# A change to a kernel

A Trainium2 kernel in raw Bass. Each change is traced through the code before it is run; then its result is given, and at the end why.

## The inputs

From the reference program:

~~~python
kernel_name = 'mk_gnn_preln_d4_gnn_r64_845fe5'
~~~

The reference program's inputs, by name, type and shape:

~~~text
x: float32 [100000, 32]
src: int32 [25000]
dst: int32 [25000]
edge_attr_32: float32 [25000, 32]
edge_attr_4: float32 [25000, 4]
edge_type_8: int32 [25000]
L0_gnn_W_l_in: float32 [64, 32]
L0_gnn_b_l_in: float32 [64]
L0_gnn_W_r_in: float32 [64, 32]
L0_gnn_W_l_out: float32 [32, 64]
L0_gnn_b_l_out: float32 [32]
L0_gnn_W_r_out: float32 [32, 64]
L1_gnn_W1: float32 [32, 128]
L1_gnn_b1: float32 [128]
L1_gnn_W2: float32 [128, 128]
L1_gnn_b2: float32 [128]
L1_gnn_W3: float32 [128, 32]
L1_gnn_b3: float32 [32]
L2_gnn_lin0_w: float32 [32, 32]
L2_gnn_lin0_b: float32 [32]
L2_gnn_en1_w: float32 [128, 32]
L2_gnn_en1_b: float32 [128]
L2_gnn_en2_w: float32 [1024, 128]
L2_gnn_en2_b: float32 [1024]
L2_gnn_conv_bias: float32 [32]
L2_gnn_gru_wih: float32 [96, 32]
L2_gnn_gru_whh: float32 [96, 32]
L2_gnn_gru_bih: float32 [96]
L2_gnn_gru_bhh: float32 [96]
L3_gnn_W1: float32 [8, 4, 32, 32]
L3_gnn_b1: float32 [8, 4, 32]
L3_gnn_W2: float32 [8, 4, 32, 32]
L3_gnn_b2: float32 [8, 4, 32]
~~~

## The kernel

This version passes the check below. Parts that the changes do not touch are left out, as marked.

~~~python
from contextlib import ExitStack
import numpy as np
import concourse.bass as bass
from concourse import mybir
P = 128
W = 512
Q = W // P
T = 4
D = 32
H0 = 64
H1 = 128
R = 8
# ... lines 13 to 22 left out
SPACES = (0, 1)
S_, D_ = SPACES
MATS = ["ident", "center", "next_quarter", "prev_quarter"] + [f"spread{t}" for t in range(T)] + ["member_mean"]
WEIGHTS = (["l0_l0", "l0_l1", "l0_r0", "l0_r1", "l0_ol0", "l0_ol1", "l0_or0", "l0_or1"]
           + [f"w1_{t}" for t in range(T)] + ["w2"] + [f"w3_{t}" for t in range(T)]
           + ["lin0", "ir", "iz", "in", "hr", "hz", "hn", "en2b", "rel_b0", "rel_b1"])
BIASES = ["b_in", "b_out", "b1", "b2", "b3", "lin0_b", "en1_b", "conv_b", "ir", "iz", "in", "hr", "hz", "hn",
          "zero", "eps", "one", "two", "r", "z", "nr", "nz", "nn"]
NB_LOADED = BIASES.index("r")
SIGNALS = ("head xb ln_c ln_relu ln_sq ln_v ln_s ln_sd ln_r0 ln_a ln_b ln_y ln_r ln_t ln agg l0a l0b l0ra l0rb l0x l0y g c1a c1b c5r lin hn hs m gr gz ghn "
           "gin r z rh npre n u1 u2 mt hrm pr rd mf scan q_head q1 q1r qd q2 q3 q4 q5 q6 q7 "
           "b1 b1r bd bk bm b3 b3t b4 tab_end carry tab_sum tab_t tab_rm zz zt ztc rg rgm oh ob obt obc th "
           "of ot oc l0x_mm deg_sd deg_r ends_row ends_sd ends_r ends_bc ends_t ends_d scattered ehp eh wep weo").split()
SHARED = dict(
    b1="q1", b1r="q1r", bd="qd", bk="q2", bm="q3", b3="q4", b3t="q5", b4="q6",
    ends_row="q1", ends_sd="q1r", ends_r="qd", ends_bc="q2", ends_t="q3", ends_d="q4", deg_sd="q5", deg_r="q6",
    ehp="q1", eh="q1r", wep="q5", weo="q6",
    m="q_head", gin="qd", npre="q2", u1="q3", u2="q4",
    agg="q1", l0a="q2", l0b="qd", l0ra="q_head", l0rb="g", l0x="hs", l0x_mm="c1a", l0y="q3",
    c1b="q5", scattered="q1", zz="q5", zt="q6", ztc="q7", rg="q1", rgm="q1r", pr="q6", oh="c5r", ob="c1a", obt="hs", obc="g", th="lin",
    tab_sum="q1", tab_t="q1r", tab_rm="q7", tab_end="c1a", carry="lin")
LOADS = "ld_gs ld_gd ld_g4 ld_x ld_d ld_w ld_ea ld_n".split()
STORES = "st_x st_tab st_tab4 st_we st_out st_d".split()
CHAINS = 4
RING = 4
def shape_matrices():
    m = {"ident": np.eye(P), "center": np.eye(P) - np.kron(np.eye(T), np.full((D, D), 1.0 / D))}
    m["member_mean"] = np.zeros((P, P))
    m["member_mean"][:, 0:T] = np.kron(np.eye(T), np.full((D, 1), 1.0 / D))
    m["next_quarter"] = np.eye(P, k=D)
    m["prev_quarter"] = np.eye(P, k=-D)
    for t in range(T):
        s = np.zeros((P, P))
        s[t * D, :] = 1.0
        m[f"spread{t}"] = s
    return np.stack([m[k] for k in MATS], 1).astype(np.float32)
class Pass:
    def __init__(self, before, uses):
        self.base, self.uses = dict(before), {}
        for (kind, u), use in uses.items():
            self.use(before, kind, u, *use)
    def use(self, before, kind, u, per, blocks):
        key = (SHARED.get(kind, kind), u)
        assert key not in self.uses, (kind, u)
        self.base[key], self.uses[key] = before.get(key, 0), (per, blocks)
        before[key] = self.base[key] + per * blocks
    def n(self, kind, u, i, sub=0):
        key = (SHARED.get(kind, kind), u)
        return i * self.uses[key][0] + (self.base[key] + sub)
    def last(self, kind, u):
        key = (SHARED.get(kind, kind), u)
        per, blocks = self.uses[key]
        return self.base[key] + per * blocks - 1
def halves(n):
    return ((n + 1) // 2, n // 2)
# ... lines 78 to 81 left out
def plan(EB, NP):
    before = {}
    out = {}
    def add(name, both="", s="", d="", times={}, blocks=(EB, EB), wide=False, gather=True, alternate=""):
        uses = {}
        for u, more in ((S_, s), (D_, d)):
            for k in (both + " " + more).split():
                uses[k, u] = (times.get(k, 1), blocks[u])
        for k in alternate.split():
            for par in (0, 1):
                uses[k, par] = (2, EB) if wide else (1, halves(EB)[par])
        out[name] = Pass(before, uses)
    K16 = {"pr": TILES, "rd": TILES}
    KR = {"zz": Q, "zt": Q, "ztc": Q, "rg": 2 * Q, "rgm": 2 * Q, "rd": 2 * Q}
    Q4 = {k: T for k in "q_head q1 q1r qd q2 q3 q4 q5 q6 q7".split()}
    tab = "tab_sum tab_t tab_rm st_tab"
    def alternate_only(name, kinds, per=1):
        for k in kinds.split():
            for par in (0, 1):
                out[name].use(before, k, par, per, halves(EB)[par])
    def add_tab(name):
        add(name, s="tab_end carry", blocks=(1, 1))
        alternate_only(name, tab)
    def ring(p):
# ... lines 106 to 112 stand in the diff
    add("P0", "head xb st_x" + LN, s="scan")
    add("WE", "ehp eh wep weo", s="ld_ea", times={"ehp": 2, "eh": 2, "wep": 2 * Q, "weo": 2 * Q})
    add_tab("T0")
    add("P1", "head st_x ld_x agg l0a l0b l0ra l0rb l0x l0x_mm", s="l0y scan", alternate="ld_gs ld_gd")
    add_tab("T1")
    add("P2", "head xb st_x ld_x ld_d g" + LN, s="scan", alternate="ld_gs ld_gd")
    add_tab("T2")
    add("P3", "head ld_d c1a g", alternate="ld_gs ld_gd")
    n4 = tuple(T * h for h in halves(EB))
# ... lines 122 to 145 left out
def gnn_kernel(nc, ins, out):
    GE = ins["edge_attr_T"].shape[1]
    EC = GE // T
    EB = EC // W
# ... lines 150 to 156 left out
    def dram(name, shape, dt=F32):
        return nc.dram_tensor(name, shape, dt, kind="Internal").ap()
    table = dram("table", (1 + EC, P))
    table4 = dram("table4", (1 + EC, T, P))
    last_of = dram("last_of", (NODES, 2))
# ... lines 162 to 168 stand in the diff
        one = lambda name: ctx.enter_context(nc.semaphore(name))
        def sems(names, n=2):
            return {k: [ctx.enter_context(nc.semaphore(f"{k}{u}")) for u in range(n)] for k in names}
        sig = {k: [None, None] for k in SIGNALS}
        for k in SIGNALS:
            for u in (0, 1):
                if k not in SHARED and (k, u) in used:
                    sig[k][u] = one(f"{k}{u}")
        for k, other in SHARED.items():
            sig[k] = sig[other]
        dma = sems([k for k in LOADS + STORES if k not in ("ld_w", "st_we", "ld_n", "st_out")])
        dma["ld_g0"] = sems(["ld_g0"], 4)["ld_g0"]
        dma.update(sems(["ld_w", "st_we"], RING))
        dma.update(sems(["ld_n", "st_out"], CHAINS))
        s_const, s_idx, s_bd, s_start, s_slot, s_settled = one("s_const"), one("s_idx"), one("s_blockdiag"), one("s_start"), one("s_slot"), one("s_settled")
        s_set, s_pset, s_aset = one("s_set_dve"), one("s_set_pe"), one("s_set_act")
        s_table, s_nodes, s_scat, s_own, s_end4 = one("s_table"), one("s_nodes"), one("s_scat"), one("s_own"), one("s_end4")
# ... lines 186 to 188 left out
        first = sb("first", [P, EC], BF16)
        scan = sb("scan", [P, EC + 1])
        h = [sb(f"h{u}", [P, EC]) for u in SPACES]
        G = [[sb(f"gathered{k}{u}", [P, W])[:] for u in SPACES] for k in (0, 1)]
        w = [[sb(f"w{k}{u}", [P, W]) for u in SPACES] for k in range(5)]
        xb = [sb(f"x_block{u}", [P, W]) for u in SPACES]
        db = [sb(f"d_block{u}", [P, W]) for u in SPACES]
        blocks4 = sb("blocks4", [P, T, W])
        hb = [blocks4[:, u, :] for u in SPACES]
        hn = [blocks4[:, 2 + u, :] for u in SPACES]
# ... lines 199 to 205 stand in the diff
        Z = [ring[2][:, k * W:k * W + W] for k in (0, 1)]
        ZT = [ring[3][:, k * W:k * W + W] for k in (0, 1)]
        mats = sb("mats", [P, len(MATS), P])
        wts = sb("wts", [P, len(WEIGHTS), P])
        bias = sb("bias", [P, len(BIASES)])
# ... lines 211 to 230 left out
        ps = ctx.enter_context(nc.psum_tensor("ps", [P, 8, W], F32))
        pA, pB, pC, pD = ([ps[:, 4 * u + k, :] for u in SPACES] for k in range(4))
# ... lines 233 to 247 left out
            def n(self, q, kind, i, sub=0):
                return q.n(kind, self.u, i, 2 * sub + self.turn)
# ... lines 250 to 255 left out
            def n(self, q, kind, i, sub=0):
                return q.n(kind, self.u, i, sub)
        chains = [Chain(c) for c in range(CHAINS)]
        space = [Space(u) for u in SPACES]
        one_col = lambda name: bias[:, BIASES.index(name):BIASES.index(name) + 1]
        mat = {k: mats[:, i, :] for i, k in enumerate(MATS)}
        wt = {k: wts[:, i, :] for i, k in enumerate(WEIGHTS)}
        def settle(eng):
            eng.sem_inc(s_settled, 1)
        def ready(eng, kind, u, n):
            eng.wait_ge(sig[kind][u], n + 1 + CREDIT)
            if eng is nc.sync or eng is nc.gpsimd:
                settle(eng)
        def spent(eng, kind, u, n, depth=1):
            eng.wait_ge(sig[kind][u], n + 1 - depth + CREDIT)
            if eng is nc.sync or eng is nc.gpsimd:
                settle(eng)
        def landed(eng, kind, u, n):
            eng.wait_ge(dma[kind][u], 16 * (n + 1) if isinstance(n, int) else (n + 1) * 16)
            if eng is nc.sync or eng is nc.gpsimd:
                settle(eng)
        def stored(eng, kind, u, n):
            eng.wait_ge(dma[kind][u], 16 * (n + 1) if isinstance(n, int) else (n + 1) * 16)
            if eng is nc.sync or eng is nc.gpsimd:
                settle(eng)
        def sweep(eng, blocks, body):
            if blocks >= 2:
                with eng.Fori(0, blocks // 2) as j:
                    for par in (0, 1):
# ... lines 285 to 290 stand in the diff
            start()
            sweep(eng, EB - 1, lambda i, par, j: body(i, par, j, *ahead(par, j)))
            last(EB - 1, (EB - 1) % 2, (EB - 1) // 2)
        def col(i):
            return bass.ts(i, W)
        def blk(t, i):
            return t[:, bass.ts(i, W)]
# ... lines 298 to 300 left out
        def pass_over(eng, name):
            for u in SPACES:
                if end_of[name][u]:
                    ready(eng, end_of[name][u], u, p_[name].last(end_of[name][u], u))
        block = ctx.enter_context(nc.Block())
        @block.sync
        def _(sp):
            for kind in SIGNALS:
                for u in (0, 1):
                    if kind not in SHARED and sig[kind][u]:
# ... lines 311 to 317 stand in the diff
                part = slice(t * D, t * D + D)
                sp.dma_start(h[0][part, :].bitcast(I32), ins["dst_fm"][t:t + 1, :].to_broadcast([D, EC])).then_inc(s_bd, 16)
                sp.dma_start(h[1][part, :].bitcast(I32), ins["dst_before_fm"][t:t + 1, :].to_broadcast([D, EC])).then_inc(s_bd, 16)
            for dst, name in ((mats, "mats"), (bias[:, 0:NB_LOADED], "biases"), (wts, "weights"), (en1, "en1"), (en2, "en2"),
# ... lines 322 to 326 left out
            sp.wait_ge(s_set, 1)
            sp.dma_start(last_of.rearrange("(p n) two -> p (n two)", p=P), scan[:, 0:NODES * 2 // P]).then_inc(s_start, 16)
            sp.dma_start(table[0:1, :], scan[0:1, 0:P]).then_inc(s_start, 16)
# ... lines 330 to 340 stand in the diff
            def d_rows(name, i, par, j):
                q = p_[name]
                spent(sp, "head", D_, q.n("head", D_, i), 2)
                sp.dma_start(G[par][D_].rearrange("p (q f) -> p q f", q=Q),
                             table[bass.ds(i * W + 1, W), :].rearrange("(q p) f -> p q f", p=P)
                             ).then_inc(dma["ld_gd"][par], 16)
            def gru_io(name):
                def tiles(i, par, j):
                    edge_matrices(p_[name], i)
                def body(i, par, j, par1, j1):
                    d_rows(name, i + 1, par1, j1)
                    tiles(i, par, j)
                sweep_ahead(sp, lambda: d_rows(name, 0, 0, 0), body, tiles)
            def edge_matrices(q, i):
                for k in range(TILES):
                    spent(sp, "rd", S_, q.n("rd", S_, i, k), RING)
                    sp.dma_start(ring[k % RING][:], net[bass.ds(i * TILES + k, 1), :, :].rearrange("a p f -> p (a f)")
                                 ).then_inc(dma["ld_w"][k % RING], 16)
            def pass_io(name, x_load=(), x_store=(), x_kind="xb", d_load=(), rows=True, tiles=False):
                q = p_[name]
                def body(i, par, j):
                    if rows:
                        d_rows(name, i, par, j)
                    for u in x_load:
# ... lines 365 to 367 left out
                        sp.dma_start(xb[u][:], x_sp[u, :, col(i)]).then_inc(dma["ld_x"][u], 16)
                    for u in d_load:
                        spent(sp, end_of[name][u], u, q.n(end_of[name][u], u, i))
                        sp.dma_start(db[u][:], d_sp[u, :, col(i)]).then_inc(dma["ld_d"][u], 16)
                    for u in x_store:
                        ready(sp, x_kind, u, q.n(x_kind, u, i))
                        sp.dma_start(x_sp[u, :, col(i)], xb[u][:]).then_inc(dma["st_x"][u], 16)
# ... lines 375 to 380 left out
            def body(i, par, j):
                ready(sp, "deg_r", par, q.n("deg_r", par, j))
                sp.dma_start(d_sp[D_, :, col(i)], w[1][par][:]).then_inc(dma["st_d"][par], 16)
            sweep(sp, EB, body)
            q2 = p_["ENDS"]
            def body(i, par, j):
                ready(sp, "ends_d", par, q2.n("ends_d", par, j))
                sp.dma_start(d_sp[S_, :, col(i)], w[1][par][:]).then_inc(dma["st_d"][par], 16)
# ... lines 389 to 392 left out
            def body(i, par, j, q=q, q2=q2):
                for u in (0, 1):
                    spent(sp, "ehp", u, q2.n("ehp", u, i, 0))
                sp.dma_start(attr_in, ins["edge_attr_T"].rearrange("d (t e) -> d t e", t=T)[:, :, col(i)]
                             ).then_inc(dma["ld_ea"][0], 16)
                for u in SPACES:
                    ready(sp, "xb", u, q.n("xb", u, i))
                    sp.dma_start(x_sp[u, :, col(i)], xb[u][:]).then_inc(dma["st_x"][u], 16)
                for t in range(T):
                    for k in range(Q):
                        b, k2 = k % 2, k // 2
                        ready(sp, "weo", b, q2.n("weo", b, i, 2 * t + k2))
                        sp.dma_start(net[bass.ds(i * TILES + (k * T + t), 1), :, :].rearrange("a p f -> p (a f)"),
                                     ring[2 * b + k2]).then_inc(dma["st_we"][2 * b + k2], 16)
            sweep(sp, EB, body)
            for u in SPACES:
                stored(sp, "st_x", u, q.last("st_x", u) + 1)
            for k in range(RING):
                stored(sp, "st_we", k, EB * TILES // RING)
# ... lines 412 to 414 left out
            pass_io("P2", x_load=SPACES, x_store=SPACES, d_load=SPACES)
            tables("T2")
            pass_io("P3", d_load=SPACES)
# ... lines 418 to 430 stand in the diff
            q = p_["P4"]
            def body(i, par, j):
                for u in SPACES:
                    spent(sp, "g", u, q.n("g", u, i))
                    sp.dma_start(db[u][:], d_sp[u, :, col(i)]).then_inc(dma["ld_d"][u], 16)
                for t in range(T):
                    spent(sp, "q_head", D_, q.n("q_head", D_, i, t), 2)
                    sp.dma_start(G[t % 2][D_].rearrange("p (q f) -> p q f", q=Q),
                                 table4[bass.ds(i * W + 1, W), t, :].rearrange("(q p) f -> p q f", p=P)
                                 ).then_inc(dma["ld_gd"][t % 2], 16)
# ... lines 441 to 453 left out
            with sp.Fori(0, NP) as i:
                for c, b in enumerate(chains):
                    spent(sp, "head", b.u, b.n(q, "head", i), 2)
                    sp.dma_start(b.g.rearrange("p (q f) -> p q f", q=Q),
                                 ins["x"][bass.ds((i * CHAINS + c) * W, W), :].rearrange("(p q) f -> p q f", q=Q)
                                 ).then_inc(dma["ld_n"][c], 16)
                for c, b in enumerate(chains):
                    ready(sp, "oc", b.u, b.n(q, "oc", i))
                    sp.dma_start(out[bass.ds((i * CHAINS + c) * W, W), :].rearrange("(p q) f -> p q f", q=Q),
                                 b.out.rearrange("p (q f) -> p q f", q=Q)).then_inc(dma["st_out"][c], 16)
# ... lines 464 to 468 left out
        def _(pool):
# ... lines 470 to 495 left out
            def body(i, par, j):
                spent(pool, "ends_row", par, q2.n("ends_row", par, j))
                spent(pool, "ends_sd", par, q2.n("ends_sd", par, j))
                fetch(i, idx["src"], slot[par], last_of, lambda k: pair_slot[par][:, k, :], s_tg[par], slots[0], 1, 0)
# ... lines 500 to 503 left out
            q3 = p_["P0"]
            x_rows = ins["x"].rearrange("r (t f) -> (r t) f", t=T)
            def body(i, par, j):
                for u, name in ((S_, "src"), (D_, "dst")):
                    spent(pool, "head", u, q3.n("head", u, i), 2)
                    fetch(i, idx[name], (slot if u == S_ else slot_d)[par], x_rows,
                          lambda k: G[par][u][:, k * D:k * D + D], dma["ld_g0"][2 * u + par], slots[0], 2, u)
# ... lines 511 to 515 left out
                def body(i, par, j):
                    spent(pool, "head", S_, q.n("head", S_, i), 2)
                    fetch(i, idx["row"], slot[par], table.rearrange("r (t f) -> (r t) f", t=T),
                          lambda k: G[par][S_][:, k * D:k * D + D], dma["ld_gs"][par], slots[0], 1, 0)
# ... lines 520 to 523 left out
            q4 = p_["P4"]
# ... lines 525 to 541 left out
            q5 = p_["P13"]
# ... lines 543 to 558 left out
        def _(pe):
            mm = nc.tensor.matmul
            def turn(dst, src):
                for k in range(Q):
                    last = nc.tensor.transpose(dst[:, k * P:k * P + P], src[:, k * P:k * P + P], mat["ident"])
                return last
# ... lines 565 to 567 left out
            def variances(q, b, i, sub=0):
                ready(pe, "ln_sq", b.u, b.n(q, "ln_sq", i, sub))
                for k in range(Q):
                    last = mm(b.small[:, k * T:k * T + T], b.w[0][:, k * P:k * P + P], member_mean, start=True, stop=True)
# ... lines 572 to 599 left out
            def edge_messages(q, i):
# ... lines 601 to 603 left out
                for k in range(Q):
                    last = mm(pC[S_][:, k * P:k * P + P], msg_rows[:, k * P:k * P + P], mat["ident"],
                              start=False, stop=(k == Q - 1))
                last.then_inc(sig["mf"][S_], 1)
            def relation_messages(q, i, kind, layer):
# ... lines 609 to 611 left out
                for g in range(Q + 1):
# ... lines 613 to 618 left out
                    if g:
                        ready(pe, "ztc", S_, q.n("ztc", S_, i, g - 1))
                        for half, bank in enumerate((pD, pA)):
                            spent(pe, "rgm", S_, q.n("rgm", S_, i, 2 * (g - 1) + half), 2)
                            for t in (0, 1):
                                at = (2 * half + t) * P
                                last = mm(bank[S_][:, t * D * R:(t + 1) * D * R], ZT[(g - 1) % 2][:, at:at + P],
# ... lines 626 to 630 left out
                for k in range(Q):
                    last = mm(pA[S_][:, k * P:k * P + P], msg_rows[:, k * P:k * P + P], mat["ident"],
# ... lines 633 to 639 left out
                def body(i, par, j):
                    ready(pe, "tab_sum", par, q.n("tab_sum", par, j))
                    spent(pe, "tab_rm", par, q.n("tab_rm", par, j))
                    turn(pD[par], tab_in[par]).then_inc(sig["tab_t"][par], 1)
# ... lines 644 to 655 left out
            def body(i, par, j):
                ready(pe, "ends_bc", par, q.n("ends_bc", par, j))
                spent(pe, "ends_d", par, q.n("ends_d", par, j))
                turn(pA[par], w[0][par]).then_inc(sig["ends_t"][par], 1)
# ... lines 660 to 663 left out
            def body(i, par, j, q=q, q2=p_["WE"]):
# ... lines 665 to 674 left out
                def hidden(t):
                    mm(pA[t % 2], en1[:], attr_in[:, t, :], start=True, stop=True).then_inc(sig["ehp"][t % 2], 1)
                hidden(0)
                for t in range(T):
# ... lines 679 to 681 left out
                    for k in range(Q):
# ... lines 683 to 686 left out
                        mm(pC[b], lhs, en2[:, W:2 * W], start=True, stop=True).then_inc(sig["wep"][b], 1)
# ... lines 688 to 690 left out
            def sage(q, u, i, state, messages):
                for k, (dst, kind) in enumerate(((pB, "l0a"), (pC, "l0b"))):
                    mm(dst[u], wt[f"l0_l{k}"], w[0][u][:], start=True, stop=False)
                    mm(dst[u], wt[f"l0_r{k}"], state, start=False, stop=True).then_inc(sig[kind][u], 1)
                ready(pe, "l0ra", u, q.n("l0ra", u, i))
                ready(pe, "l0rb", u, q.n("l0rb", u, i))
                if messages:
                    mm(pA[u], wt["l0_ol0"], w[1][u][:], start=True, stop=False)
                    mm(pA[u], wt["l0_ol1"], w[2][u][:], start=False, stop=True).then_inc(sig["l0y"][u], 1)
                mm(pD[u], wt["l0_or0"], w[1][u][:], start=True, stop=False)
                mm(pD[u], wt["l0_or1"], w[2][u][:], start=False, stop=True).then_inc(sig["l0x_mm"][u], 1)
            def body(i, par, j, q=q):
                for u in SPACES:
                    head(q, u, i, par, j, ("ld_gs", "ld_gd")[u], end_of["P1"][u])
                for u in SPACES:
                    ready(pe, "agg", u, q.n("agg", u, i))
                    sage(q, u, i, blk(h[u], i), u == S_)
# ... lines 708 to 710 left out
            def body(i, par, j, q=q):
                for u in SPACES:
                    head(q, u, i, par, j, ("ld_gs", "ld_gd")[u], end_of["P2"][u])
                layer_norm(q, space, i)
# ... lines 715 to 717 left out
            def body(i, par, j, q=q):
                for u in SPACES:
                    head(q, u, i, par, j, ("ld_gs", "ld_gd")[u], end_of["P3"][u])
            sweep(pe, EB, body)
# ... lines 722 to 728 stand in the diff
                    mm(pB[par], mat[f"spread{t}"], db[par][:], start=True, stop=True
# ... lines 730 to 764 stand in the diff
            def body(i, par, j, q=q):
                for u in SPACES:
                    head(q, u, i, par, j, ("ld_gs", "ld_gd")[u], end_of["P5"][u])
                layer_norm(q, space, i)
                for u in SPACES:
                    ready(pe, "ln", u, q.n("ln", u, i))
                    mm(pD[u], wt["lin0"], hb[u], start=True, stop=True).then_inc(sig["lin"][u], 1)
                edge_messages(q, i)
            sweep(pe, EB, body)
            tables("T5", "P5")
            for k, name in enumerate(GRU_PASSES):
# ... lines 776 to 784 left out
                def messages(i, par, j, q=q):
# ... lines 786 to 788 left out
                    for k in range(Q):
                        last = mm(pC[S_][:, k * P:k * P + P], sum_rows[par][:, k * P:k * P + P], mat["ident"],
                                  start=False, stop=(k == Q - 1))
                    last.then_inc(sig["mf"][S_], 1)
                def body(i, par, j, par1, j1):
                    step(i + 1, par1, j1)
                    messages(i, par, j)
# ... lines 796 to 798 left out
            def body(i, par, j, q=q):
                for u in SPACES:
                    head(q, u, i, par, j, ("ld_gs", "ld_gd")[u], end_of["P11"][u])
                    gru(q, u, i, blk(h[u], i))
                layer_norm(q, space[:1], i)
                relation_messages(q, i, "ln", 0)
# ... lines 805 to 807 left out
            def body(i, par, j, q=q):
                head(q, S_, i, par, j, "ld_gs", "scan")
                relation_messages(q, i, "th", 1)
# ... lines 811 to 815 left out
            with pe.Fori(0, NP) as i:
# ... lines 817 to 831 left out
                for t in range(T):
# ... lines 833 to 836 left out
                    for b in chains:
                        ready(pe, "q1r", b.u, b.n(q, "q1r", i, t))
                        mm(b.a, wt["w2"], b.w[1], start=True, stop=True).then_inc(sig["q5"][b.u], 1)
                    for b in chains:
                        ready(pe, "q6", b.u, b.n(q, "q6", i, t))
                        mm(b.b, wt[f"w3_{t}"], b.w[2], start=(t == 0), stop=(t == T - 1)).then_inc(sig["q7"][b.u], 1)
                layer_norm(q, chains, i, 2)
                for b in chains:
                    ready(pe, "ln", b.u, b.n(q, "ln", i, 2))
                    mm(b.a, wt["lin0"], b.h, start=True, stop=True).then_inc(sig["lin"][b.u], 1)
                for k in range(STEPS):
                    for b in chains:
                        ready(pe, "hn", b.u, b.n(q, "hn", i, k))
                        mm(b.a, wt["hr"], b.new, start=True, stop=True).then_inc(sig["gr"][b.u], 1)
                        mm(b.b, wt["hz"], b.new, start=True, stop=True).then_inc(sig["gz"][b.u], 1)
                    for b in chains:
                        ready(pe, "r", b.u, b.n(q, "r", i, k))
                        mm(b.a, wt["hn"], b.new, start=True, stop=True).then_inc(sig["ghn"][b.u], 1)
                for b in chains:
                    ready(pe, "of", b.u, b.n(q, "of", i))
                    turn(b.a, b.w[0]).then_inc(sig["ot"][b.u], 1)
            q = p_["P13"]
            def body(i, par, j, q=q):
                head(q, D_, i, par, j, "ld_gd", "oc")
                ready(pe, "of", D_, q.n("of", D_, i))
                turn(pB[D_], w[0][D_]).then_inc(sig["ot"][D_], 1)
            sweep(pe, EB, body)
        @block.scalar
        def _(act):
            f = nc.scalar.activation
            def layer_norm(q, bs, i, sub=0):
                for b in bs:
                    ready(act, "ln_c", b.u, b.n(q, "ln_c", i, sub))
                    f(b.w[0], b.centred, ACT.Square).then_inc(sig["ln_sq"][b.u], 1)
                    f(b.w[1], b.centred, ACT.Relu).then_inc(sig["ln_relu"][b.u], 1)
                for b in bs:
                    ready(act, "ln_s", b.u, b.n(q, "ln_s", i, sub))
# ... lines 874 to 884 stand in the diff
                    f(dst[u][:], src[u], ACT.Relu, bias=one_col("b_in")).then_inc(sig[out_kind][u], 1)
            def gru(q, u, i):
                ready(act, "gr", u, q.n("gr", u, i))
                f(w[1][u][:], pB[u], ACT.Sigmoid, bias=one_col("r")).then_inc(sig["r"][u], 1)
                ready(act, "gz", u, q.n("gz", u, i))
                f(w[2][u][:], pC[u], ACT.Sigmoid, bias=one_col("z")).then_inc(sig["z"][u], 1)
            def gru_new(q, u, i):
                ready(act, "npre", u, q.n("npre", u, i))
                f(w[1][u][:], w[4][u][:], ACT.Tanh, bias=one_col("in")).then_inc(sig["n"][u], 1)
            def rows(q, i):
                ready(act, "mt", S_, q.n("mt", S_, i))
                f(h_rows[:], pB[S_], ACT.Copy).then_inc(sig["hrm"][S_], 1)
            def relation(q, i):
                rows(q, i)
                ready(act, "obt", S_, q.n("obt", S_, i))
                f(w[1][S_][:], pC[S_], ACT.Copy).then_inc(sig["obc"][S_], 1)
                for g in range(Q):
                    ready(act, "zt", S_, q.n("zt", S_, i, g))
                    spent(act, "rg", S_, q.n("rg", S_, i, 2 * g), 3)
                    f(ZT[g % 2], (pB, pC)[g % 2][S_], ACT.Copy).then_inc(sig["ztc"][S_], 1)
            act.wait_ge(s_const, 16 * 10)
            q = p_["T_setup"]
            def body(i, par, j, q=q):
                ready(act, "tab_sum", par, q.n("tab_sum", par, j))
                spent(act, "deg_r", par, q.n("deg_r", par, j))
                f(w[0][par][:], tab_in[par][:], ACT.Sqrt, bias=one_col("two")).then_inc(sig["deg_sd"][par], 1)
                ready(act, "tab_t", par, q.n("tab_t", par, j))
                f(ends[:, bass.ds(i * TILES, TILES), 1:2],
                  pD[par].rearrange("p (k f) -> p k f", f=D)[:, :, 0:1], ACT.Identity, bias=one_col("one")
                  ).then_inc(sig["tab_rm"][par], 1)
            sweep(act, EB, body)
            q = p_["ENDS"]
            def body(i, par, j, q=q):
                act.wait_ge(s_tg[par], (j + 1) * (16 * TILES))
                spent(act, "ends_bc", par, q.n("ends_bc", par, j))
                f(deg_small[par][:].rearrange("p (k a) -> p k a", a=1), pair_slot[par][:, :, 1:2], ACT.Sqrt, bias=one_col("one")
                  ).then_inc(sig["ends_sd"][par], 1)
                ready(act, "ends_t", par, q.n("ends_t", par, j))
                stored(act, "st_d", par, q.n("st_d", par, j))
                f(w[1][par][:], pA[par], ACT.Copy).then_inc(sig["ends_d"][par], 1)
# ... lines 925 to 928 left out
            def body(i, par, j, q=q, q2=p_["WE"]):
                for u in SPACES:
                    ready(act, "head", u, q.n("head", u, i))
                    stored(act, "st_x", u, q.n("st_x", u, i))
                    f(xb[u][:], pA[u], ACT.Copy).then_inc(sig["xb"][u], 1)
                layer_norm(q, space, i)
                def hidden(t):
                    ready(act, "ehp", t % 2, q2.n("ehp", t % 2, i, t // 2))
                    f(w[0][t % 2][:], pA[t % 2], ACT.Relu, bias=one_col("en1_b")).then_inc(sig["eh"][t % 2], 1)
                hidden(0)
                for t in range(T):
                    if t + 1 < T:
                        hidden(t + 1)
                    for k in (0, 2):
                        ready(act, "wep", 0, q2.n("wep", 0, i, 2 * t + k // 2))
                        stored(act, "st_we", k // 2, i * T + t)
                        f(ring[k // 2], ps[:, 1:3, :].rearrange("p a f -> p (a f)"), ACT.Copy).then_inc(sig["weo"][0], 1)
# ... lines 946 to 948 left out
            def body(i, par, j, q=q):
                for u in SPACES:
                    ready(act, "head", u, q.n("head", u, i))
                    f(w[0][u][:], pA[u], ACT.Copy).then_inc(sig["agg"][u], 1)
                for u in SPACES:
                    sage(q, u, i)
# ... lines 955 to 957 left out
            def body(i, par, j, q=q):
                layer_norm(q, space, i)
            sweep(act, EB, body)
# ... lines 961 to 984 stand in the diff
            def body(i, par, j, q=q):
                for u in SPACES:
                    ready(act, "c1b", u, q.n("c1b", u, i))
                    f(w[2][u][:], w[1][u][:], ACT.Relu, bias=one_col("b3")).then_inc(sig["c5r"][u], 1)
                layer_norm(q, space, i)
                for u in SPACES:
                    ready(act, "lin", u, q.n("lin", u, i))
                    f(hn[u], pD[u], ACT.Relu, bias=one_col("lin0_b")).then_inc(sig["hn"][u], 1)
                rows(q, i)
            sweep(act, EB, body)
            tables("T5")
            def gru_pass(q, more):
                def body(i, par, j):
                    for u in SPACES:
                        ready(act, "head", u, q.n("head", u, i))
                        f(w[0][u][:], pA[u], ACT.Relu, bias=one_col("conv_b")).then_inc(sig["m"][u], 1)
                        gru(q, u, i)
                    for u in SPACES:
                        gru_new(q, u, i)
                    more(i, par, j)
                sweep(act, EB, body)
            for k, name in enumerate(GRU_PASSES):
                def new_rows(i, par, j, q=p_[name]):
                    ready(act, "mt", S_, q.n("mt", S_, i))
                    spent(act, "pr", S_, q.n("pr", S_, i), TILES + 1)
                    f(state_rows[par][:], pB[S_], ACT.Copy).then_inc(sig["hrm"][S_], 1)
# ... lines 1011 to 1018 left out
            def body(i, par, j, q=q):
                ready(act, "head", S_, q.n("head", S_, i))
                f(hb[S_], pA[S_], ACT.Tanh).then_inc(sig["th"][S_], 1)
                relation(q, i)
# ... lines 1023 to 1066 left out
            def body(i, par, j, q=q):
                ready(act, "ot", D_, q.n("ot", D_, i))
                spent(act, "scattered", D_, q.n("scattered", D_, i))
                f(db[D_][:], pB[D_], ACT.Copy).then_inc(sig["oc"][D_], 1)
            sweep(act, EB, body)
        @block.vector
        def _(dve):
# ... lines 1074 to 1232 left out
            for t in range(T):
                last = v.tensor_copy(spread_bf[:, t, :], mat[f"spread{t}"])
# ... lines 1235 to 1269 left out
            def body(i, par, j, q=q):
                for u in SPACES:
                    landed(dve, "ld_x", u, q.n("ld_x", u, i))
                    sage(q, u, i, 0, "l0x")
                ready(dve, "l0y", S_, q.n("l0y", S_, i))
                run_sums(q, i, pA[S_])
# ... lines 1276 to 1278 left out
            def body(i, par, j, q=q):
# ... lines 1280 to 1284 left out
                for u in SPACES:
                    ready(dve, "ln", u, q.n("ln", u, i))
                    landed(dve, "ld_d", u, q.n("ld_d", u, i))
                    v.tensor_tensor(blk(h[u], i), hb[u], db[u][:], ALU.mult).then_inc(sig["g"][u], 1)
# ... lines 1289 to 1293 left out
            def body(i, par, j, q=q):
                for u in SPACES:
                    ready(dve, "head", u, q.n("head", u, i))
                    v.tensor_tensor(w[0][u][:], blk(h[u], i), pA[u], ALU.add).then_inc(sig["c1a"][u], 1)
                for u in SPACES:
                    ready(dve, "c1a", u, q.n("c1a", u, i))
                    landed(dve, "ld_d", u, q.n("ld_d", u, i))
                    v.tensor_tensor(blk(h[u], i), w[0][u][:], db[u][:], ALU.mult).then_inc(sig["g"][u], 1)
# ... lines 1302 to 1304 left out
            for t in range(T):
                def body(i, par, j, t=t, q=q):
                    off = t * halves(EB)[par]
                    ready(dve, "b1r", par, q.n("b1r", par, j, off))
                    ready(dve, "bd", par, q.n("bd", par, j, off))
                    v.tensor_tensor(w[2][par][:], w[1][par][:], pB[par], ALU.mult).then_inc(sig["bm"][par], 1)
# ... lines 1311 to 1313 left out
                    v.tensor_tensor_scan(w[3][par][:], pC[par], w[2][par][:], carry[:], ALU.mult, ALU.add
                                         ).then_inc(sig["b3"][par], 1)
                    ready(dve, "b3", par, q.n("b3", par, j, off))
# ... lines 1317 to 1319 left out
            def body(i, par, j, q=q):
                for t in range(T):
                    for u in SPACES:
# ... lines 1323 to 1333 stand in the diff
                    ready(dve, "q7", u, q.n("q7", u, i, T - 1))
                    v.tensor_tensor(blk(h[u], i), pD[u], db[u][:], ALU.mult).then_inc(sig["g"][u], 1)
                ready(dve, "g", S_, q.n("g", S_, i))
                run_sums(q, i, blk(h[S_], i))
# ... lines 1338 to 1340 left out
            def body(i, par, j, q=q):
                for u in SPACES:
                    ready(dve, "head", u, q.n("head", u, i))
                    v.tensor_tensor(w[0][u][:], blk(h[u], i), pA[u], ALU.add).then_inc(sig["c1a"][u], 1)
                for u in SPACES:
                    ready(dve, "c1a", u, q.n("c1a", u, i))
                    landed(dve, "ld_d", u, q.n("ld_d", u, i))
                    v.tensor_tensor(w[1][u][:], w[0][u][:], db[u][:], ALU.mult).then_inc(sig["c1b"][u], 1)
# ... lines 1349 to 1353 left out
                for u in SPACES:
                    ready(dve, "hn", u, q.n("hn", u, i))
                    settle(dve)
                    v.tensor_copy(blk(h[u], i), hn[u]).then_inc(sig["hs"][u], 1)
# ... lines 1358 to 1360 left out
            for k, name in enumerate(GRU_PASSES):
                q = p_[name]
                def own_state(q, i):
                    ready(dve, "hn", S_, q.n("hn", S_, i))
                    settle(dve)
                    v.tensor_copy(blk(h[S_], i), hn[S_]).then_inc(sig["hs"][S_], 1)
# ... lines 1367 to 1375 left out
                def body(i, par, j, par1, j1, q=q):
                    edge_tiles(q, i, state_rows[par], sum_rows[par], stages(q, i + 1))
                def last(i, par, j, q=q):
                    edge_tiles(q, i, state_rows[par], sum_rows[par], {})
# ... lines 1380 to 1396 left out
            def body(i, par, j, q=q):
                relation_messages(q, i)
# ... lines 1399 to 1429 left out
            def body(i, par, j, q=q):
                ready(dve, "head", D_, q.n("head", D_, i))
                landed(dve, "ld_x", D_, q.n("ld_x", D_, i))
                v.tensor_tensor(w[0][D_][:], xb[D_][:], pA[D_], ALU.add).then_inc(sig["of"][D_], 1)
            sweep(dve, EB, body)
def kernel(**inputs):
# ... lines 1436 to 1443 left out
    EB = -(-edges // (W * T))
    NR, EC = NP * CHAINS * W, EB * W
# ... lines 1446 to 1454 left out
    before = _np.concatenate([_np.full((1,), -1, dst.dtype), dst[:-1]])
    after = _np.concatenate([dst[1:], _np.full((1,), -1, dst.dtype)])
    def quarters(v):
        return _np.ascontiguousarray(v.reshape(T, EC))
    def four(m, rows, cols, r_step=None, c_step=None, ts=range(T)):
# ... lines 1460 to 1516 left out
~~~

## The check

Each version is built for the chip and then run in the instruction-level simulator with its race detector on. The run must end, and the outputs must be finite and agree with the reference within bounds. A version can fail by a data race, a semaphore race, a deadlock, NaN or inf, wrong values, a read of memory that it has not written, or a refusal by the build. The simulator fills memory that was never written with NaN and refuses most reads of bytes that still belong to an earlier tile.

## Change 1, to the kernel above

~~~diff
--- before.py
+++ after.py
@@ -106,7 +106,7 @@
         for slot in range(RING):
             p.use(before, "ld_w", slot, TILES // RING, EB)
     add_tab("T_setup")
-    before["st_tab", 0] = before["st_tab", 1] = 0
+    before["st_tab", 0] = before["st_tab", 1] = 1
     alternate_only("T_setup", "deg_sd deg_r st_d")
     add("ENDS")
     alternate_only("ENDS", "ends_row ends_sd ends_r ends_bc ends_t ends_d st_d")
@@ -162,7 +162,7 @@
     x_sp = dram("x_sp", (2, P, EC))
     d_sp = dram("d_sp", (2, P, EC))
     net = dram("net", (SLOT_TILES, P, D * D))
-    prime = dram("prime", (16, P))
+    prime = dram("prime", (32, P))
     with ExitStack() as ctx:
         def sb(name, shape, dt=F32):
             return ctx.enter_context(nc.sbuf_tensor(name, shape, dt))
@@ -199,7 +199,7 @@
         attr_in = blocks4[0:D, :, :]
         h_rows, msg_rows = w[3][0], w[4][0]
         state_rows, sum_rows = xb, db
-        tab_in, tab_out = w[3], w[4]
+        tab_in, tab_out = w[3], [w[4][0], w[4][1], w[2][0], w[2][1]]
         ring_all = sb("ring", [P, RING * D * D])
         ring = [ring_all[:, k * D * D:(k + 1) * D * D] for k in range(RING)]
         picked = [ring[k][:, 0:W] for k in (0, 1)]
@@ -285,6 +285,14 @@
                         body(j * 2 + par, par, j)
             if blocks % 2:
                 body(blocks - 1, 0, blocks // 2)
+        def sweep_rows(eng, body):
+            n = len(tab_out)
+            if EB >= n:
+                with eng.Fori(0, EB // n) as trip:
+                    for k in range(n):
+                        body(trip * n + k, k % 2, trip * (n // 2) + k // 2, k)
+            for i in range(EB // n * n, EB):
+                body(i, i % 2, i // 2, i % n)
         def ahead(par, j):
             return 1 - par, j + par
         def sweep_ahead(eng, start, body, last):
@@ -311,7 +319,7 @@
                         sp.sem_inc(sig[kind][u], CREDIT)
             at = 0
             for kind in STORES:
-                for x in dma[kind]:
+                for x in dma[kind] * (2 if kind == "st_tab" else 1):
                     sp.dma_start(prime[at:at + 1, :], ins["mats"][at:at + 1, 0, :]).then_inc(x, 16)
                     at += 1
             for t in range(T):
@@ -330,11 +338,11 @@
             sp.dma_start(table4[0:1].rearrange("a t f -> a (t f)"), scan[0:1, 0:T * P]).then_inc(s_start, 16)
             def tables(name):
                 q = p_[name]
-                def body(i, par, j):
+                def body(i, par, j, buffer):
                     ready(sp, "tab_rm", par, q.n("tab_rm", par, j))
                     sp.dma_start(table[bass.ds(i * W + 1, W), :].rearrange("(q p) f -> p q f", p=P),
-                                 tab_out[par][:].rearrange("p (q f) -> p q f", q=Q)).then_inc(dma["st_tab"][par], 16)
-                sweep(sp, EB, body)
+                                 tab_out[buffer][:].rearrange("p (q f) -> p q f", q=Q)).then_inc(dma["st_tab"][par], 16)
+                sweep_rows(sp, body)
                 for par in (0, 1):
                     stored(sp, "st_tab", par, q.last("st_tab", par) + 1)
                 sp.sem_inc(s_table, 1)
@@ -418,13 +426,17 @@
             pass_over(sp, "P3")
             q = p_["T3"]
             for t in range(T):
-                def body(i, par, j, t=t):
+                def load(i, par, j, t=t):
                     spent(sp, "bd", par, q.n("bd", par, j, t * halves(EB)[par]))
                     sp.dma_start(db[par][:], d_sp[S_, :, col(i)]).then_inc(dma["ld_d"][par], 16)
+                def store(i, par, j, t=t):
                     ready(sp, "b4", par, q.n("b4", par, j, t * halves(EB)[par]))
                     sp.dma_start(table4[bass.ds(i * W + 1, W), t, :].rearrange("(q p) f -> p q f", p=P),
                                  w[4][par][:].rearrange("p (q f) -> p q f", q=Q)).then_inc(dma["st_tab4"][par], 16)
-                sweep(sp, EB, body)
+                def body(i, par, j, par1, j1):
+                    load(i + 1, par1, j1)
+                    store(i, par, j)
+                sweep_ahead(sp, lambda: load(0, 0, 0), body, store)
             for par in (0, 1):
                 stored(sp, "st_tab4", par, q.last("st_tab4", par) + 1)
             sp.sem_inc(s_table, 1)
@@ -722,7 +734,7 @@
             pass_over(pe, "P3")
             q = p_["T3"]
             for t in range(T):
-                def body(i, par, j, t=t, q=q):
+                def products(i, par, j, t=t, q=q):
                     spent(pe, "b4", par, q.n("b4", par, j, t * halves(EB)[par]))
                     mm(pA[par], wt[f"w1_{t}"], blk(h[S_], i), start=True, stop=True).then_inc(sig["b1"][par], 1)
                     landed(pe, "ld_d", par, q.n("ld_d", par, j, t * halves(EB)[par]))
@@ -730,35 +742,53 @@
                        ).then_inc(sig["bd"][par], 1)
                     mm(pC[par], spread_bf[:, t, :], blk(keep, i), start=True, stop=True
                        ).then_inc(sig["bk"][par], 1)
+                def sums(i, par, j, t=t, q=q):
                     ready(pe, "b3", par, q.n("b3", par, j, t * halves(EB)[par]))
                     turn(pD[par], w[3][par]).then_inc(sig["b3t"][par], 1)
-                sweep(pe, EB, body)
+                def body(i, par, j, par1, j1):
+                    products(i + 1, par1, j1)
+                    sums(i, par, j)
+                sweep_ahead(pe, lambda: products(0, 0, 0), body, sums)
             for par in (0, 1):
                 ready(pe, "b4", par, q.last("b4", par))
             q = p_["P4"]
             def body(i, par, j, q=q):
-                for t in range(T):
-                    for u in SPACES:
-                        if u == S_:
-                            pe.wait_ge(dma["ld_g4"][t % 2], (i * 2 + (t // 2 + 1)) * (16 * Q))
-                        else:
-                            landed(pe, "ld_gd", t % 2, q.n("ld_gd", t % 2, i, t // 2))
-                        spent(pe, "q3", u, q.n("q3", u, i, t))
-                        turn(pA[u], G[t % 2][u]).then_inc(sig["q_head"][u], 1)
-                        spent(pe, "q6", u, q.n("q6", u, i, t))
-                        mm(pB[u], wt[f"w1_{t}"], blk(h[u], i), start=True, stop=True).then_inc(sig["q1"][u], 1)
-                        spent(pe, "q4", u, q.n("q4", u, i, t))
-                        landed(pe, "ld_d", u, q.n("ld_d", u, i))
-                        mm(pC[u], mat[f"spread{t}"], db[u][:], start=True, stop=True).then_inc(sig["qd"][u], 1)
-                    for u in SPACES:
-                        ready(pe, "q4", u, q.n("q4", u, i, t))
-                        mm(pB[u], wt["w2"], w[2][u][:], start=True, stop=True).then_inc(sig["q5"][u], 1)
-                    for u in SPACES:
-                        ready(pe, "q6", u, q.n("q6", u, i, t))
-                        if t == 0:
-                            spent(pe, "g", u, q.n("g", u, i))
-                        mm(pD[u], wt[f"w3_{t}"], w[3][u][:], start=(t == 0), stop=(t == T - 1)
-                           ).then_inc(sig["q7"][u], 1)
+                def rows(u, t):
+                    if u == S_:
+                        pe.wait_ge(dma["ld_g4"][t % 2], (i * 2 + (t // 2 + 1)) * (16 * Q))
+                    else:
+                        landed(pe, "ld_gd", t % 2, q.n("ld_gd", t % 2, i, t // 2))
+                    spent(pe, "q3", u, q.n("q3", u, i, t))
+                    turn(pA[u], G[t % 2][u]).then_inc(sig["q_head"][u], 1)
+                    spent(pe, "q6", u, q.n("q6", u, i, t))
+                    mm(pB[u], wt[f"w1_{t}"], blk(h[u], i), start=True, stop=True).then_inc(sig["q1"][u], 1)
+                def degrees(u, t):
+                    spent(pe, "q4", u, q.n("q4", u, i, t))
+                    landed(pe, "ld_d", u, q.n("ld_d", u, i))
+                    mm(pC[u], mat[f"spread{t}"], db[u][:], start=True, stop=True).then_inc(sig["qd"][u], 1)
+                def second(u, t):
+                    ready(pe, "q4", u, q.n("q4", u, i, t))
+                    mm(pB[u], wt["w2"], w[2][u][:], start=True, stop=True).then_inc(sig["q5"][u], 1)
+                def third(u, t):
+                    ready(pe, "q6", u, q.n("q6", u, i, t))
+                    if t == 0:
+                        spent(pe, "g", u, q.n("g", u, i))
+                    mm(pD[u], wt[f"w3_{t}"], w[3][u][:], start=(t == 0), stop=(t == T - 1)
+                       ).then_inc(sig["q7"][u], 1)
+                for t in range(T + 1):
+                    if t < T:
+                        rows(S_, t)
+                    if t:
+                        second(D_, t - 1)
+                    if t < T:
+                        degrees(S_, t)
+                    if t:
+                        third(D_, t - 1)
+                    if t < T:
+                        rows(D_, t)
+                        second(S_, t)
+                        degrees(D_, t)
+                        third(S_, t)
             sweep(pe, EB, body)
             tables("T4", "P4")
             q = p_["P5"]
@@ -874,11 +904,11 @@
                     f(b.root, b.var, ACT.Sqrt).then_inc(sig["ln_sd"][b.u], 1)
             def tables(name):
                 q = p_[name]
-                def body(i, par, j):
+                def body(i, par, j, buffer):
                     ready(act, "tab_t", par, q.n("tab_t", par, j))
-                    stored(act, "st_tab", par, q.n("st_tab", par, j))
-                    f(tab_out[par][:], pD[par], ACT.Copy).then_inc(sig["tab_rm"][par], 1)
-                sweep(act, EB, body)
+                    stored(act, "st_tab", par, q.n("st_tab", par, j, -1))
+                    f(tab_out[buffer][:], pD[par], ACT.Copy).then_inc(sig["tab_rm"][par], 1)
+                sweep_rows(act, body)
             def sage(q, u, i):
                 for k, (src, dst, kind, out_kind) in enumerate(((pB, w[1], "l0a", "l0ra"), (pC, w[2], "l0b", "l0rb"))):
                     ready(act, kind, u, q.n(kind, u, i))
@@ -961,24 +991,35 @@
             tables("T2")
             q = p_["T3"]
             for t in range(T):
-                def body(i, par, j, t=t, q=q):
+                def hidden(i, par, j, t=t, q=q):
+                    ready(act, "b1", par, q.n("b1", par, j, t * halves(EB)[par]))
+                    f(w[1][par][:], pA[par], ACT.Relu, bias=one_col("b1")).then_inc(sig["b1r"][par], 1)
+                def sums(i, par, j, t=t, q=q):
                     off = t * halves(EB)[par]
-                    ready(act, "b1", par, q.n("b1", par, j, off))
-                    f(w[1][par][:], pA[par], ACT.Relu, bias=one_col("b1")).then_inc(sig["b1r"][par], 1)
                     ready(act, "b3t", par, q.n("b3t", par, j, off))
                     stored(act, "st_tab4", par, q.n("st_tab4", par, j, off))
                     f(w[4][par][:], pD[par], ACT.Copy).then_inc(sig["b4"][par], 1)
-                sweep(act, EB, body)
+                def body(i, par, j, par1, j1):
+                    hidden(i + 1, par1, j1)
+                    sums(i, par, j)
+                sweep_ahead(act, lambda: hidden(0, 0, 0), body, sums)
             q = p_["P4"]
             def body(i, par, j, q=q):
-                for t in range(T):
-                    for u in SPACES:
-                        ready(act, "q1", u, q.n("q1", u, i, t))
-                        f(w[1][u][:], pB[u], ACT.Relu, bias=one_col("b1")).then_inc(sig["q1r"][u], 1)
-                    for u in SPACES:
-                        ready(act, "q5", u, q.n("q5", u, i, t))
-                        spent(act, "q7", u, q.n("q7", u, i, t))
-                        f(w[3][u][:], pB[u], ACT.Relu, bias=one_col("b2")).then_inc(sig["q6"][u], 1)
+                def first(u, t):
+                    ready(act, "q1", u, q.n("q1", u, i, t))
+                    f(w[1][u][:], pB[u], ACT.Relu, bias=one_col("b1")).then_inc(sig["q1r"][u], 1)
+                def second(u, t):
+                    ready(act, "q5", u, q.n("q5", u, i, t))
+                    spent(act, "q7", u, q.n("q7", u, i, t))
+                    f(w[3][u][:], pB[u], ACT.Relu, bias=one_col("b2")).then_inc(sig["q6"][u], 1)
+                for t in range(T + 1):
+                    if t < T:
+                        first(S_, t)
+                    if t:
+                        second(D_, t - 1)
+                    if t < T:
+                        first(D_, t)
+                        second(S_, t)
             sweep(act, EB, body)
             tables("T4")
             q = p_["P5"]
@@ -1323,11 +1364,9 @@
                         ready(dve, "q1r", u, q.n("q1r", u, i, t))
                         ready(dve, "qd", u, q.n("qd", u, i, t))
                         v.tensor_tensor(w[2][u][:], w[1][u][:], pC[u], ALU.mult).then_inc(sig["q2"][u], 1)
-                    for u in SPACES:
                         ready(dve, "q2", u, q.n("q2", u, i, t))
                         ready(dve, "q_head", u, q.n("q_head", u, i, t))
                         v.tensor_tensor(w[4][u][:], w[2][u][:], pA[u], ALU.add).then_inc(sig["q3"][u], 1)
-                    for u in SPACES:
                         ready(dve, "q3", u, q.n("q3", u, i, t))
                         v.tensor_tensor(w[2][u][:], w[4][u][:], pC[u], ALU.mult).then_inc(sig["q4"][u], 1)
                 for u in SPACES:
~~~

### Trace

1. The hunks in order.
 - `plan`: the count of `st_tab` after T_setup restarts at 1 instead of 0.
 - `prime`: 16 rows become 32.
 - `tab_out`: from `w[4]` to four buffers, adding `w[2][0]` and `w[2][1]`.
 - `sweep_rows` is new: a Fori of four blocks, plus a static tail.
 - Priming loop: each `st_tab` semaphore is primed twice.
 - sync `tables`: stores from `tab_out[buffer]`, still incrementing `dma["st_tab"][par]`.
 - sync T3: the load of block i+1 goes before the store of block i.
 - tensor T3: `products(i+1)` before `sums(i)`.
 - tensor P4: the spaces are staggered over T+1 rounds.
 - scalar `tables`: waits with sub -1 and writes `tab_out[buffer]`.
 - scalar T3 and P4: the same reorderings.
 - vector P4: two `for u` lines removed.

2. Priming bounds. The semaphores in `STORES` are st_x 2, st_tab 2, st_tab4 2, st_we 4, st_out 4, st_d 2, which is 16. The doubled `st_tab` makes 18 rows. `prime` has 32 and `mats` has 128 partitions, so the index `at` stays inside both.

3. Do the `st_tab` counts add up? Two primes give 32. T0 has base 1, so `last` is 1 + h - 1 = h with h blocks of that parity. The sync wait `stored(..., q.last(...) + 1)` is 16*(h+2) = 32 + 16h, the full total. For scalar, `q.n("st_tab", par, j, -1)` is j, and the wait is 16*(j+1): 16 at j=0, 32 at j=1, 48 at j=2. Buffers: i=0 takes k=0, i=2 takes k=2, i=4 takes k=0 again, so parity 0 returns to a buffer after two j. At j=2 the wait for 48 is meant as "both primes and store j=0". As totals the arithmetic is sound, in T1 and later too.

4. Does 48 identify store j=0, though? Before the change the wait at j was for every earlier store of that parity, so one store per semaphore was in flight. Now scalar fills `tab_out[0]` for i=0 and `tab_out[2]` for i=2. Sync issues both stores with `.then_inc(dma["st_tab"][par], 16)` on the same `st_tab[0]`, and nothing between them waits for the first to land: sync's body has only `ready(sp, "tab_rm", ...)`. The Trainium skill's DMA page says a DMA's 16 comes as separate increments from engines that finish independently, and that two DMAs in flight on one semaphore let a threshold pass before the first has fully landed. It asks for one semaphore per in-flight slot.

 So at i=4 the value 48 = 32 + 16 can be met by, say, 10 increments of store j=0 and 6 of store j=1. Scalar may then overwrite `tab_out[0]` with `f(tab_out[buffer][:], pD[par], ACT.Copy)` while store 0 still reads it. No other line orders them: the `tab_t` wait comes from tensor work, which depends on `tab_rm`, not on the store. The wait can be met by different increments. It needs EB of at least 5.

5. The start shows the same shape without regard to EB. Sync issues the primes as `for x in dma[kind] * 2`: st_tab0, st_tab1, st_tab0, st_tab1. Both primes of `st_tab[0]` are in flight together. Scalar's first T0 wait is for 16 at j=0, a partial value. Does a printed line make all 32 arrive earlier? Lines 322 to 326 are left out, so a wait there cannot be excluded. The harm is nil, since the primes write only `prime`.

6. Are the new buffers `w[2][0]` and `w[2][1]` otherwise free? In T1 the earlier readers are P1's `mm(pA[u], wt["l0_ol1"], w[2][u][:])` and `mm(pD[u], wt["l0_or1"], w[2][u][:])`; the transpose that raises `tab_t` follows on tensor, whose matmuls complete in program order. After T2 the next writer of `w[2]` is T3's `bm`, behind P3, whose rows are loaded after sync's final `stored` of all stores. The vector's `tables` body is left out; whether it uses `w[2]` cannot be read. What is printed shows no clash.

7. T3 pipelining. Tensor: products 0, products 1, sums 0, products 2, sums 1. `products(2)` waits `spent(pe, "b4", 0, ...)` for b4 of block 0; scalar runs hidden 0, hidden 1, sums 0, so b4(0) is reached without needing block 2. Sync: load 0, load 1, store 0, load 2; load 2 wants bd(0), already done. No cycle. Overwrites: `w[1][0]` by hidden 2 comes after b1(2), hence after b4(0), hence after bm(0) has read it. Parities use banks 0-3 and 4-7. The last block goes through `last(EB - 1, ...)`, and the next t starts at block 0 with its parity's b4 awaited.

8. P4 stagger, first trips. Tensor: rows S0, degrees S0, rows D0, second S0, degrees D0, third S0; then rows S1, second D0, degrees S1, third D0, rows D1. Scalar: first S0, first D0, second S0, first S1, second D0, first D1. `third(S,0)` needs q6(S,0), which scalar reaches after first D0, whose rows were issued. `third(D,0)` needs q6(D,0), behind first S1, whose rows S1 was issued. Vector takes S then D per t, matching. At the last round t=4 only second D3 and third D3 remain, closing q7 before vector's `ready(dve, "q7", ...)`.
 Buffers: `w[2][S]` for t=1 is written after q1r(S,1), which follows q6(S,0) and so the read by `second(S,0)`. `w[3][u]` is guarded by `spent(act, "q7", ...)`. pD[S] and pD[D] are different banks, each with its own start at t=0. Vector waits q2 and q3 on itself within u. This closes without a fault.

9. Weighing. The reorderings hold and the totals agree, so a hang or a build refusal is not indicated. The fault is `st_tab[par]`, one semaphore carrying two stores, and two primes, in flight, with waits at intermediate values. It appears first at scalar's T0 wait for 16, then with real harm at block 4, where a buffer overwrite becomes possible. The forecast is a semaphore race; the data race on `tab_out[0]` is its consequence. The doubt left is whether the detector treats same-queue stores as distinct increments and what the omitted lines wait for.

Verdict before the run: it fails with a semaphore race (chance of passing: 21 in 100).

### Result

The version failed with a semaphore race.

~~~text
SemaphoreRace: Activation (I-13824) waits for semaphore $201 st_tab0 >= 48, which can be met by SP (I-735) (incremented it to 48) and also by SP (I-765) (incremented it to 64): on hardware the wait may pass after either.
~~~

## Trying a fix

Step 4 found it: I-735 (to 48) and I-765 (to 64) are two unordered SP stores on `st_tab0`, while Activation waits for 48. Each `tab_out` buffer needs its own semaphore; the four `st_we` ones, drained before T0, serve without enlarging the semaphore pool.

~~~diff
--- before.py
+++ after.py
@@ -43,5 +43,5 @@
     tab_sum="q1", tab_t="q1r", tab_rm="q7", tab_end="c1a", carry="lin")
 LOADS = "ld_gs ld_gd ld_g4 ld_x ld_d ld_w ld_ea ld_n".split()
-STORES = "st_x st_tab st_tab4 st_we st_out st_d".split()
+STORES = "st_x st_tab4 st_we st_out st_d".split()
 CHAINS = 4
 RING = 4
@@ -98,6 +98,7 @@
     def alternate_only(name, kinds, per=1):
         for k in kinds.split():
-            for par in (0, 1):
-                out[name].use(before, k, par, per, halves(EB)[par])
+            n = RING if k == "st_tab" else 2
+            for slot in range(n):
+                out[name].use(before, k, slot, per, (EB + n - 1 - slot) // n)
     def add_tab(name):
         add(name, s="tab_end carry", blocks=(1, 1))
@@ -107,5 +108,6 @@
             p.use(before, "ld_w", slot, TILES // RING, EB)
     add_tab("T_setup")
-    before["st_tab", 0] = before["st_tab", 1] = 1
+    for slot in range(RING):
+        before["st_tab", slot] = EB * TILES // RING
     alternate_only("T_setup", "deg_sd deg_r st_d")
     add("ENDS")
@@ -180,4 +182,5 @@
         dma["ld_g0"] = sems(["ld_g0"], 4)["ld_g0"]
         dma.update(sems(["ld_w", "st_we"], RING))
+        dma["st_tab"] = dma["st_we"]
         dma.update(sems(["ld_n", "st_out"], CHAINS))
         s_const, s_idx, s_bd, s_start, s_slot, s_settled = one("s_const"), one("s_idx"), one("s_blockdiag"), one("s_start"), one("s_slot"), one("s_settled")
@@ -291,7 +294,7 @@
                 with eng.Fori(0, EB // n) as trip:
                     for k in range(n):
-                        body(trip * n + k, k % 2, trip * (n // 2) + k // 2, k)
+                        body(trip * n + k, k % 2, trip * (n // 2) + k // 2, k, trip)
             for i in range(EB // n * n, EB):
-                body(i, i % 2, i // 2, i % n)
+                body(i, i % 2, i // 2, i % n, i // n)
         def ahead(par, j):
             return 1 - par, j + par
@@ -320,5 +323,5 @@
             at = 0
             for kind in STORES:
-                for x in dma[kind] * (2 if kind == "st_tab" else 1):
+                for x in dma[kind]:
                     sp.dma_start(prime[at:at + 1, :], ins["mats"][at:at + 1, 0, :]).then_inc(x, 16)
                     at += 1
@@ -339,11 +342,11 @@
             def tables(name):
                 q = p_[name]
-                def body(i, par, j, buffer):
+                def body(i, par, j, buffer, trip):
                     ready(sp, "tab_rm", par, q.n("tab_rm", par, j))
                     sp.dma_start(table[bass.ds(i * W + 1, W), :].rearrange("(q p) f -> p q f", p=P),
-                                 tab_out[buffer][:].rearrange("p (q f) -> p q f", q=Q)).then_inc(dma["st_tab"][par], 16)
+                                 tab_out[buffer][:].rearrange("p (q f) -> p q f", q=Q)).then_inc(dma["st_tab"][buffer], 16)
                 sweep_rows(sp, body)
-                for par in (0, 1):
-                    stored(sp, "st_tab", par, q.last("st_tab", par) + 1)
+                for buffer in range(RING):
+                    stored(sp, "st_tab", buffer, q.last("st_tab", buffer) + 1)
                 sp.sem_inc(s_table, 1)
             def d_rows(name, i, par, j):
@@ -905,7 +908,7 @@
             def tables(name):
                 q = p_[name]
-                def body(i, par, j, buffer):
+                def body(i, par, j, buffer, trip):
                     ready(act, "tab_t", par, q.n("tab_t", par, j))
-                    stored(act, "st_tab", par, q.n("st_tab", par, j, -1))
+                    stored(act, "st_tab", buffer, q.n("st_tab", buffer, trip))
                     f(tab_out[buffer][:], pD[par], ACT.Copy).then_inc(sig["tab_rm"][par], 1)
                 sweep_rows(act, body)
~~~

Each semaphore then has one table store in flight, and its next store follows Activation's wait. The base `EB * TILES // RING` plus the prime matches the total that SP awaits after WE. New risks are a left-out user of `st_tab` counts or of `STORES`, a left-out `tables` body that uses `w[2]`, and a second race in the T3 or P4 reordering; these are moderate. Chance of passing: 73 in 100.

The patched version passed the check.

The run confirms one semaphore per `tab_out` buffer; on a chip the patched version was not run. It cures the fault and keeps four buffers and the T3 and P4 reorderings. Sharing `st_we` makes Activation wait for no WE store that SP does not also await, but ties the table counts to WE's total through `EB * TILES // RING`. `prime` keeps 32 rows where 14 are now used. No hunk was tested alone, and the printed code shows no other place to mend.

## Why change 1 failed

The rule stands on the Trainium skill's DMA page: two DMAs in flight on one semaphore can meet a threshold before the first has landed, so where a wait must single out one of them, each in-flight slot needs its own. A chip could be harmed: scalar may overwrite `tab_out[0]` while it is still being stored (not run). Before the change each parity had one buffer, and scalar's wait covered every earlier store of that parity.

The trace in hindsight. Step 4 decided it, with the right wait, value and pair of stores.

Step 9 says "It appears first at scalar's T0 wait for 16"; the run does not bear that out, since the reported wait is one for 48.

Step 5's second fault, two primes on one semaphore, was not reported. The patched version primes each semaphore once, so it lacks that fault whether or not it was real.

The message does not name the pass: if the reported wait is T0's at j=2, EB is at least 5. The result shows that the checker counts two stores from the same issuer as different increments. Step 6 rested on the vector's unprinted `tables` body. The patched version keeps the `w[2]` buffers and the T3 and P4 reorderings, and passes in the simulator.

To carry over. When a change adds buffers so that more DMAs can be in flight, check that no wait stands for only some of the DMAs that can be in flight on its semaphore. One semaphore for each buffer ensures this here; totals that add up do not show which store a partial count stands for.
